# A change to a kernel

A Trainium2 kernel in raw Bass. Each change is traced through the code before it is run; then its result is given, and at the end why.

## The inputs

The reference program's inputs, by name, type and shape:

~~~text
x: float32 [16, 256, 128]
ctx_1024: float32 [16, 64, 128]
mask_BxS2_bf0: bool [16, 64]
mask_BxS2_bk0: bool [16, 64]
g_xattn: float32 [2]
g_ffn: float32 [2]
L0_xattn_Wq: float32 [128, 128]
L0_xattn_bq: float32 [128]
L0_xattn_Wk: float32 [128, 128]
L0_xattn_bk: float32 [128]
L0_xattn_Wv: float32 [128, 128]
L0_xattn_bv: float32 [128]
L0_xattn_Wo: float32 [128, 128]
L0_xattn_bo: float32 [128]
L0_ffn_router_w: float32 [128, 4]
L0_ffn_router_b: float32 [4]
L0_ffn_w1: float32 [4, 128, 512]
L0_ffn_w3: float32 [4, 128, 512]
L0_ffn_w2: float32 [4, 512, 128]
L1_xattn_ln_x_w: float32 [128]
L1_xattn_ln_x_b: float32 [128]
L1_xattn_ln_l_w: float32 [128]
L1_xattn_ln_l_b: float32 [128]
L1_xattn_Wq: float32 [128, 512]
L1_xattn_Wkv: float32 [128, 1024]
L1_xattn_q_scale: float32 [64]
L1_xattn_k_scale: float32 [64]
L1_xattn_Wo: float32 [512, 128]
L1_xattn_ln_o_w: float32 [128]
L1_xattn_ln_o_b: float32 [128]
L1_ffn_Wg: float32 [8, 128]
L1_ffn_routing_bias: float32 [8]
L1_ffn_W1: float32 [8, 341, 128]
L1_ffn_W2: float32 [8, 341, 128]
L1_ffn_W3: float32 [8, 128, 341]
L1_ffn_Ws1: float32 [341, 128]
L1_ffn_Ws2: float32 [341, 128]
L1_ffn_Ws3: float32 [128, 341]
~~~

## The kernel

This version passes the check below. Parts that the changes do not touch are left out, as marked.

~~~python
from contextlib import ExitStack
import concourse.bass as bass
import numpy as np
from concourse import mybir
F32 = mybir.dt.float32
F32R = mybir.dt.float32r
I32 = mybir.dt.int32
U8 = mybir.dt.uint8
ACT = mybir.ActivationFunctionType
ALU = mybir.AluOpType
AX = mybir.AxisListType
P = 128
NB, NT, NCTX = 16, 256, 64
# ... lines 14 to 17 left out
H1, C1 = 8, 64
# ... lines 19 to 21 left out
NEG = -float(np.finfo(np.float32).max)
# ... lines 23 to 33 left out
        self.sem, self.base, self.k, self.round, self.per = sem, 0, 0, 0, 0
    def start(self, i, per):
        self.round, self.per, self.k = i, per, 0
    def value(self):
        return self.round * self.per + (self.base + self.k)
    def end_body(self):
        assert self.k == self.per, (self.k, self.per)
    def end(self, rounds):
        self.base += rounds * self.per
        self.round, self.per, self.k = 0, 0, 0
# ... lines 44 to 52 left out
    scale = np.float32(C0 ** -0.5)
    rope = np.concatenate([cos[:, :NCTX], sin[:, :NCTX], cos[:, QPOS:] * scale, sin[:, QPOS:] * scale], 1)
    eye = np.eye(P, dtype=np.float32)
# ... lines 56 to 86 left out
    chunks = lambda w: w.reshape(w.shape[0], -1, P, P).transpose(2, 0, 1, 3).reshape(P, -1)
# ... lines 88 to 105 left out
def ffn_plan(layer):
    if layer == 0:
        n, f, chunks = E0, F0, 4
    else:
        n, f, chunks = E1 + 1, F1, 3
# ... lines 111 to 113 left out
    def __init__(self, layer, before=None, jobs=0):
        self.plan = ffn_plan(layer)
        self.units, self.experts, self.chunks = len(self.plan), self.plan[-1][0] + 1, self.plan[-1][1] + 1
# ... lines 117 to 127 left out
WA_COLS = 3 * H1 * C1
# ... lines 129 to 132 left out
        for at in range(0, cols, STAGE):
            jobs.append((src, at, dst, at, min(STAGE, cols - at)))
    return jobs
def build(nc, ins, out, stop="D"):
    ctx = ExitStack()
    JOBS = split_jobs()
# ... lines 139 to 142 left out
    with ctx:
        def sb(name, shape, dt=F32, scope=ctx):
            return scope.enter_context(nc.sbuf_tensor(name, shape, dt))
        def sem(name):
# ... lines 147 to 149 left out
        wa_hi, wa_lo = sb("wa_hi", [P, WA_COLS], F32R), sb("wa_lo", [P, WA_COLS], F32R)
# ... lines 151 to 159 left out
        kmask = sb("kmask", [P, NB, NCTX], U8)
        tg = sb("tg", [P, 4])
        stat = sb("stat", [P, 4, 6])
        mv = sb("mv", [P, 4, 2])
# ... lines 164 to 168 left out
        def col(name):
            k = COLS.index(name)
            return cols[:, k:k + 1]
# ... lines 172 to 174 left out
        eye = C("eye")
        bank = [ctx.enter_context(nc.psum_tensor(f"bank{i}", [P, 512], F32)) for i in range(8)]
# ... lines 177 to 214 left out
        cmp_gt = sb("cmp_gt", [P, 4, E1 * E1], scope=scope_f)
        cmp_eq = sb("cmp_eq", [P, 4, E1 * E1], scope=scope_f)
        g2 = sb("g2", [P, 4, 2 * E1], F32R, scope=scope_f)
        gT = sb("gT", [2 * E1, 2, BLK], F32R, scope=scope_f)
        scope_f.close()
# ... lines 220 to 234 stand in the diff
        qcT = sb("qcT", [P, 4, NT], scope=scope_c)
        kcT = sb("kcT", [P, 4, KEYS], scope=scope_c)
        sc = sb("sc", [P, 2, 4, KEYS], scope=scope_c)
        rs_qk = sb("rs_qk", [P, 3, 48], scope=scope_c)
        on1 = sb("on1", [P, 2, 2, P], scope=scope_c)
        smx = sb("smx", [P, 4, 4], scope=scope_c)
        smx2 = sb("smx2", [P, 4, 4], scope=scope_c)
        pcT = sb("pcT", [P, 3, 512], scope=scope_c)
        ocT = sb("ocT", [P, 4, NT], scope=scope_c)
        yn = sb("yn", [P, 2, P], scope=scope_c)
        qks = sb("qks", [P, 1], scope=scope_c)
        lno = sb("lno", [P, 2, P], scope=scope_c)
        scope_c.close()
        x_loaded, small_loaded = sem("x_loaded"), sem("small_loaded")
        staged = [sem("staged_0"), sem("staged_1")]
        split, split_hi = sem("split"), sem("split_hi")
        sel_ready = sem("sel_ready")
        rw_ready = sem("rw_ready")
        gate_ready = sem("gate_ready")
        stored = sem("stored")
        dve_own = Chain(sem("dve_own"))
        a_k, a_kdone, a_ctxdup, a_xq, a_t, a_xqT, a_qv, a_q, a_v, a_kb, a_s, a_sm, a_exp, a_pt, a_pT, a_pv, a_on, \
            a_ot, a_oT, a_y, a_x = (sem(n) for n in (
# ... lines 258 to 260 left out
        f_xn, f_t, f_xhi, f_xlo, f_lg, f_lgd, f_ex, f_g2, f_gt, f_gT = (sem(n) for n in (
            "f_xn", "f_x_turned", "f_x_hi", "f_x_lo", "f_logits", "f_logits_read", "f_gate_exp", "f_gate", "f_gate_turned", "f_gT"))
        f_up, f_silu, f_h, f_hi, f_lo, f_down, f_y, f_G, f_gbc, f_yg, f_acc, f_at, f_x = (sem(n) for n in (
            "f_up", "f_silu", "f_h", "f_h_hi", "f_h_lo", "f_down", "f_y", "f_gate_spread", "f_gate_bc", "f_yg",
            "f_acc", "f_acc_turned", "f_x"))
        ctx_loaded = sem("ctx_loaded")
        c_cn, c_ct, c_c32, c_chi, c_clo, c_setup = (sem(n) for n in (
            "c_ctx_rows", "c_ctx_turned", "c_ctx32", "c_ctx_hi", "c_ctx_lo", "c_setup"))
        c_xn, c_t, c_lat32, c_hi, c_lo, c_proj, c_qk, c_sq, c_ss, c_v, c_kn, c_qt, c_tev = (sem(n) for n in (
            "c_rows", "c_turned", "c_lat32", "c_kv_hi", "c_kv_lo", "c_projected", "c_qk_read", "c_squares", "c_sums",
            "c_values_read", "c_keys_normed", "c_qk_turned", "c_qk_turned_read"))
        c_s, c_sm, c_nb, c_exp, c_pt, c_pT0, c_pT1, c_pT2, c_pv, c_oT, c_y, c_yd, c_x, c_rq, c_on, c_ot = (sem(n) for n in (
# ... lines 273 to 278 stand in the diff
            a, y, s = buf[:, 0, 0:n], buf[:, 1, 0:n], buf[:, 2, 0:n]
            def link(ins):
                dve_own.k += 1
                ins.then_inc(dve_own.sem, 1)
                dve.wait_ge(dve_own.sem, dve_own.value())
            if least is None:
                link(dve.tensor_scalar(a, v, mul, add, ALU.mult, ALU.add))
# ... lines 286 to 294 left out
        RSQRT_STEPS = 12
        def linker(dve):
            def link(ins):
                dve_own.k += 1
                ins.then_inc(dve_own.sem, 1)
                dve.wait_ge(dve_own.sem, dve_own.value())
# ... lines 301 to 303 left out
        def _(sp):
# ... lines 305 to 309 left out
            for n, (src, at, _, _, width) in enumerate(JOBS[:JOBS_C] if stop < "C" else JOBS):
                if n == JOBS_C:
                    sp.wait_ge(f_x, NBLK)
                    sp.dma_start(ctxr[:, :, :], ins["ctx"].rearrange("(t p) d -> p t d", p=P)).then_inc(ctx_loaded, 16)
                if n >= 2:
                    sp.wait_ge(split, n - 1)
                sp.dma_start(stage[:, n % 2, 0:width], ins[src][:, at:at + width]).then_inc(staged[n % 2], 16)
# ... lines 317 to 328 left out
        def _(pool):
            def split_job(n):
                src, at, dst, to, width = JOBS[n]
                hi, lo = {"w": (w_hi, w_lo), "wa": (wa_hi, wa_lo)}[dst]
                st = stage[:, n % 2, 0:width]
                pool.wait_ge(staged[n % 2], 16 * (n // 2 + 1))
                pool.tensor_scalar(hi[:, to:to + width], st, 1.0, None, ALU.mult).then_inc(split_hi, 1)
# ... lines 336 to 361 left out
        def _(pe):
# ... lines 363 to 422 left out
            def ffn(L):
# ... lines 424 to 470 left out
                def spread(n, e, k):
# ... lines 472 to 475 left out
                    at = (L.sel0 + e - L.gated0) * P
                    pe.matmul(bank[6][:, :], sel[0:2 * E, at:at + P], gT[0:2 * E, k, :], start=True,
                              stop=True).then_inc(f_G, 1)
                def one_block(i, k, more):
# ... lines 480 to 497 left out
                    if k == 1:
                        for u in (U - 2, U - 1):
                            down(blk * U + u, u, 1, blk * X + L.plan[u][0])
                        acc_turn(blk, 1, blk + 2 if more else blk + 1)
# ... lines 502 to 504 left out
                pe.wait_ge(split, L.jobs)
                with pe.Fori(0, NBLK // 2 - 1) as i:
                    one_block(i, 0, True)
                    one_block(i, 1, True)
                one_block(NBLK // 2 - 1, 0, True)
# ... lines 510 to 575 stand in the diff
                for it in range(4):
                    h = 2 * g + it // 2
# ... lines 578 to 592 stand in the diff
            def c_out(n):
                pe.wait_ge(c_oT, 4 * n + 4)
                for t in range(2):
                    for g in range(4):
# ... lines 597 to 642 stand in the diff
                    pe.wait_ge(c_cn, half + 1)
                    for t in range(4):
                        mm = pe.transpose(bank[half][:, t * P:(t + 1) * P], ctxr[:, 4 * half + t, :], eye)
                    mm.then_inc(c_ct, 1)
# ... lines 647 to 664 stand in the diff
            if stop >= "C":
                pass_c()
            if stop >= "D":
                ffn(L1)
        @block.scalar
        def _(act):
            act.wait_ge(small_loaded, SMALL)
            act.activation(tg[:, :], row("g"), ACT.Tanh).then_inc(gate_ready, 1)
            act.copy(sel[:, :], C("sel")).then_inc(rw_ready, 1)
            def a_ctxdup_copy(i):
                act.wait_ge(a_qv, i)
                src = ctxT[:, ds(i * P, P)].rearrange("p (b j) -> p b j", b=2)
                for d in range(2):
                    ins_ = act.copy(ctxdup[:, :, d, :], src)
                ins_.then_inc(a_ctxdup, 1)
# ... lines 680 to 683 left out
            def a_body(i, last):
# ... lines 685 to 694 left out
                act.copy(pT[:, 4:8, :].rearrange("p a b -> p (a b)"), bank[6][:, :]).then_inc(a_pT, 1)
                act.wait_ge(a_ot, i + 1)
                act.copy(oT[:, :, 192:256], bank[7][:, P:2 * P].rearrange("p (b j) -> p b j", b=2)).then_inc(a_oT, 1)
# ... lines 698 to 702 left out
            def ffn(L):
                U, X, E = L.units, L.experts, L.E
                def x_hi(n, k):
                    act.wait_ge(f_t, L.blocks + n + 1)
                    act.copy(xs_hi[:, k, :], bank[7][:, :]).then_inc(f_xhi, 1)
# ... lines 708 to 710 left out
                def gates_in(n, k):
                    act.wait_ge(f_gt, L.blocks + n + 1)
                    act.copy(gT[0:2 * E, k, :], bank[7][0:2 * E, :]).then_inc(f_gT, 1)
                def unit(n, u, k):
# ... lines 715 to 720 left out
                    act.copy(h_hi[0:width, s, :], h32[0:width, s, :]).then_inc(f_hi, 1)
                def gate_bc(n, e, k):
# ... lines 723 to 726 left out
                    act.copy(g_bc[:, (k * X + e) % 2, :], bank[6][:, :]).then_inc(f_gbc, 1)
                def one_block(i, k, more):
                    blk = i * 2 + k
                    for u, (e, c, *_) in enumerate(L.plan):
# ... lines 731 to 735 left out
                        if more and u == SLOT_LOGITS + 2:
                            gate_exp(blk + 1)
                        if more and u == SLOT_GATE_TURN + 1:
                            gates_in(blk + 1, 1 - k)
                x_hi(0, 0)
                gate_exp(0)
                gates_in(0, 0)
                with act.Fori(0, NBLK // 2 - 1) as i:
                    one_block(i, 0, True)
# ... lines 745 to 786 stand in the diff
                act.copy(pcT[0:NCTX, 2, :], bank[2 + (3 * g + 2) % 2][0:NCTX, :]).then_inc(c_pT2, 1)
# ... lines 788 to 820 stand in the diff
                for half in range(2):
                    act.wait_ge(c_ct, half + 1)
                    act.wait_ge(c_clo, half)
                    act.activation(sq[:, :], bank[half][:, :], ACT.Identity, scale=col("ln_x_w"),
                                   bias=col("ln_x_b")).then_inc(c_c32, 1)
                    act.wait_ge(c_c32, half + 1)
# ... lines 827 to 845 stand in the diff
                pass_c()
            if stop >= "D":
                ffn(L1)
        @block.vector
        def _(dve):
            link = linker(dve)
            def waited(it=0):
                dve.memset(hold[:, it:it + 1], 0.0)
            def a_rows(i):
                for b in range(2):
                    dve.bn_stats(stat[:, b, :], x[:, ds(i * 4 + 2 * b + 1, 1), :].rearrange("p a d -> p (a d)"))\
                       .then_inc(dve_own.sem, 1)
                    dve_own.k += 1
                dve.wait_ge(dve_own.sem, dve_own.value())
                waited()
                for b in range(2):
                    ins_ = dve.bn_aggr(mv[:, b, :], stat[:, b, :])
# ... lines 863 to 865 left out
                for b in range(2):
                    ins_ = dve.tensor_scalar(xq[:, b, :], x[:, ds(i * 4 + 2 * b + 1, 1), :].rearrange("p a d -> p (a d)"),
                                             mv[:, b, 0:1], r[:, b:b + 1], ALU.subtract, ALU.mult)
                ins_.then_inc(a_xq, 1)
            ROWS_STEPS = 2 + 1 + RSQRT_STEPS
            def wide(ap, n):
                return ap.unsqueeze(1).to_broadcast([P, n, ap.shape[1]])
            def a_operands(i):
# ... lines 874 to 885 left out
                ins_ = dve.tensor_tensor(vt, v3(0, 256), wide(row("bv"), 2), ALU.add)
                ins_.then_inc(a_v, 1)
                dve.wait_ge(a_v, i + 1)
            def a_vbd(i):
                dve.tensor_tensor(vbd[:, :, :, :].rearrange("p b h c -> p (b h) c"),
                                  vtmp[:, :].rearrange("p (h c) -> p h c", c=16), wide(C("vhalf"), 16),
                                  ALU.mult).then_inc(a_kb, 1)
            def a_body(i, last):
                dve.wait_ge(a_s, i + 1)
                for g in range(4):
                    ins_ = dve.tensor_tensor(sm[:, 4 * g:4 * g + 4, :],
# ... lines 897 to 926 left out
            for r0, c0, n in ((0, 0, E0), (2 * E0, E0, E1)):
                ins_ = dve.tensor_copy(rw_r[:, r0:r0 + n], rw[:, c0:c0 + n])
# ... lines 929 to 937 left out
            for half in range(2):
                kr = krope[:, half * 512:(half + 1) * 512].rearrange("p (b j) -> p b j", j=NCTX)
                kt = ktmp[:, :].rearrange("p (b j) -> p b j", j=NCTX)
# ... lines 941 to 955 left out
            steps = 2 + 2 + 1 + ROWS_STEPS + 1
# ... lines 957 to 964 left out
            def ffn(L):
                U, X, E = L.units, L.experts, L.E
                def rows_in(n):
# ... lines 968 to 971 left out
                    for t in range(4):
                        ins_ = dve.bn_aggr(mv[:, t, :], stat[:, t, :])
                    link(ins_)
                    r = rsqrt(dve, mv[:, :, 1], 4, 1.0, LN_EPS)
                    for t in range(4):
                        ins_ = dve.tensor_scalar(xn[:, t, :], x[:, ds(n * 4 + t, 1), :].rearrange("p a d -> p (a d)"),
# ... lines 978 to 1024 left out
                def weigh_expert(blk, e, k):
# ... lines 1026 to 1028 left out
                    if e == 0:
                        to = acc[:, k, :]
                        dve.wait_ge(f_at, L.blocks + (blk if k == 0 else blk - 1))
                    else:
                        to = yg[:, e % 2, :]
                        done = blk * (X - 1) + e - 1
                        dve.wait_ge(f_acc, L.adds + (done - 1 if e > 2 else blk * (X - 1)))
                    if e < L.gated0:
                        dve.tensor_scalar(to, y, tg[:, L.g:L.g + 1], None, ALU.mult).then_inc(f_yg, 1)
                    else:
                        dve.wait_ge(f_gbc, L.gates + blk * E + (e - L.gated0) + 1)
                        dve.tensor_tensor(to, y, g_bc[:, (k * X + e) % 2, :], ALU.mult).then_inc(f_yg, 1)
# ... lines 1041 to 1082 left out
            def c_rows(n):
                for t in range(2):
                    ins_ = dve.bn_stats(stat[:, t, :], x[:, ds(n * 2 + t, 1), :].rearrange("p a d -> p (a d)"))
                link(ins_)
                waited()
                for t in range(2):
                    ins_ = dve.bn_aggr(mv[:, t, :], stat[:, t, :])
                link(ins_)
                r = rsqrt(dve, mv[:, 0:2, 1], 2, 1.0 + LN_EPS, LN_EPS * LN_EPS)
                for t in range(2):
# ... lines 1093 to 1102 stand in the diff
                dve.tensor_reduce(ss[0:r, j, :], sq[0:r, :].rearrange("p (h c) -> p h c", h=H1), AX.X, ALU.add)\
                   .then_inc(c_ss, 1)
            def c_norms(n):
                dve.wait_ge(c_ss, 5 * n + 5)
                y = rsqrt(dve, ss[:, :, :].rearrange("p j h -> p (j h)"), 40, 0.0, 0.0, least=1e-24, buf=rs_qk)
                dve.wait_ge(c_qk, 5 * n + 5)
                for t in range(3):
                    r = TILE_ROWS[t]
                    k3 = k32[0:r, t, :].rearrange("p (h c) -> p h c", h=H1)
                    ins_ = dve.tensor_tensor(k3, k3, y[0:r, 16 + 8 * t:24 + 8 * t].unsqueeze(2).to_broadcast([r, H1, C1]),
# ... lines 1113 to 1153 stand in the diff
                m = 4 * n + g
                small = smx if g % 2 == 0 else smx2
                dve.wait_ge(c_pv, m + 1)
                link(dve.reciprocal(small[:, 3, :], small[:, 2, :]))
                if not isinstance(n, int) or m >= 2:
                    dve.wait_ge(c_ot, m - 1)
                inv = small[:, 3, :].rearrange("p (h t) -> p h t", h=2).unsqueeze(3).to_broadcast([P, 2, 2, C1])
# ... lines 1161 to 1170 stand in the diff
                    ins_ = dve.bn_aggr(mv[:, 2 + t, :], stat[:, 2 + t, :])
# ... lines 1172 to 1219 stand in the diff
                    link(dve.tensor_scalar(lno[:, k, :], row(name), tg[:, 1:2], None, ALU.mult))
                dve.tensor_scalar(qks[:, :], col("q_scale"), col("k_scale"), float(C1 ** 0.5), ALU.mult, ALU.mult)\
                   .then_inc(c_setup, 1)
                for half in range(2):
                    for t in range(4):
                        ins_ = dve.bn_stats(stat[:, t, :], ctxr[:, 4 * half + t, :])
                    link(ins_)
                    for t in range(4):
                        ins_ = dve.bn_aggr(mv[:, t, :], stat[:, t, :])
                    link(ins_)
                    r = rsqrt(dve, mv[:, :, 1], 4, 1.0, LN_EPS)
                    for t in range(4):
                        c_ = ctxr[:, 4 * half + t, :]
                        ins_ = dve.tensor_scalar(c_, c_, mv[:, t, 0:1], r[:, t:t + 1], ALU.subtract, ALU.mult)
                    ins_.then_inc(c_cn, 1)
                    dve.wait_ge(c_cn, half + 1)
                for half in range(2):
                    dve.wait_ge(c_chi, half + 1)
                    a, b = half * 512, (half + 1) * 512
                    dve.tensor_tensor(ctx_lo[:, a:b], sq[:, :], ctx_hi[:, a:b].bitcast(F32), ALU.subtract)\
# ... lines 1240 to 1266 stand in the diff
            if stop >= "C":
                pass_c()
            if stop >= "D":
                ffn(L1)
def kernel(**inputs):
# ... lines 1272 to 1281 left out
~~~

## The check

Each version is built for the chip and then run in the instruction-level simulator with its race detector on. The run must end, and the outputs must be finite and agree with the reference within bounds. A version can fail by a data race, a semaphore race, a deadlock, NaN or inf, wrong values, a read of memory that it has not written, or a refusal by the build. The simulator fills memory that was never written with NaN and refuses most reads of bytes that still belong to an earlier tile.

## Change 1, to the kernel above

~~~diff
--- before.py
+++ after.py
@@ -220,15 +220,14 @@
         scope_c = ExitStack()
         KEYS = NT + NCTX
         ctx_hi, ctx_lo = (sb(n, [P, NB * NCTX], F32R, scope=scope_c) for n in ("ctx_hi", "ctx_lo"))
-        kneg = sb("kneg", [P, NB, NCTX], scope=scope_c)
         key_row = sb("key_row", [P, KEYS], scope=scope_c)
-        ctxr = sb("ctxr", [P, NB // 2, P], scope=scope_c)
         latn = sb("latn", [P, 2, P], scope=scope_c)
         lat32 = sb("lat32", [P, NT], scope=scope_c)
-        kv_hi, kv_lo = (sb(n, [P, KEYS], F32R, scope=scope_c) for n in ("kv_hi", "kv_lo"))
+        kv_hi, kv_lo = (sb(n, [P, 2, KEYS], F32R, scope=scope_c) for n in ("kv_hi", "kv_lo"))
         q32 = sb("q32", [P, 2, 512], scope=scope_c)
+        ctxr = q32[:, :, :].rearrange("p t (a d) -> p (t a) d", a=4)
         k32 = sb("k32", [P, 3, 512], scope=scope_c)
-        v32 = sb("v32", [P, 3, 512], scope=scope_c)
+        v32 = sb("v32", [P, 2, 3, 512], scope=scope_c)
         sq = sb("sq", [P, 512], scope=scope_c)
         ss = sb("ss", [P, 5, H1], scope=scope_c)
         rq = sb("rq", [P, 2, H1], scope=scope_c)
@@ -273,6 +272,9 @@
             "c_scores", "c_masked", "c_bias", "c_exp", "c_p_turned", "c_pT0", "c_pT1", "c_pT2", "c_pv",
             "c_oT", "c_y", "c_y_read", "c_x", "c_rq", "c_on", "c_o_turned"))
         TILE_ROWS = (P, P, NCTX)
+        CHUNKS = (("q", 0), ("k", 0), ("k", 1), ("q", 2), ("k", 2), ("k", 3))
+        def n_from(n, first):
+            return not isinstance(n, int) or n >= first
         ds = bass.ds
         def rsqrt(dve, v, n, mul, add, least=None, buf=None):
             buf = rs if buf is None else buf
@@ -510,66 +512,73 @@
                 one_block(NBLK // 2 - 1, 1, False)
             def c_turn(n):
                 pe.wait_ge(c_xn, n + 1)
-                if not isinstance(n, int) or n > 0:
-                    pe.wait_ge(c_v, 3 * n - 1)
+                if n_from(n, 2):
+                    pe.wait_ge(c_oT, 4 * n - 6)
                 for t in range(2):
-                    mm = pe.transpose(bank[5][:, t * P:(t + 1) * P], latn[:, t, :], eye)
+                    mm = pe.transpose(bank[7][:, t * P:(t + 1) * P], latn[:, t, :], eye)
                 mm.then_inc(c_t, 1)
-            def c_project(n, j):
+            def c_project(n, par, j):
                 if j == 0:
                     pe.wait_ge(c_lo, n + 1)
+                    if n_from(n, 1):
+                        pe.wait_ge(c_v, 3 * n - 1)
                 elif j == 1:
-                    pe.wait_ge(c_v, 3 * n)
+                    if n_from(n, 1):
+                        pe.wait_ge(c_v, 3 * n)
                 elif j < 5:
                     pe.wait_ge(c_qk, 5 * n + j - 1)
-                elif j == 5:
-                    pe.wait_ge(c_tev, 6 * n + 6)
-                elif j == 7:
+                elif j < 7:
+                    pe.wait_ge(c_tev, 6 * n + 11 - j)
+                else:
                     pe.wait_ge(c_v, 3 * n + 1)
                 t, w0 = (j, 0) if j < 2 else (j - 2, 512) if j < 5 else (j - 5, 1024)
                 r = TILE_ROWS[t]
-                for q, (xt, wt) in enumerate(((kv_hi, wa_hi), (kv_hi, wa_lo), (kv_lo, wa_hi))):
-                    mm = pe.matmul(bank[5 + j % 2][0:r, :], xt[:, t * P:t * P + r], wt[:, w0:w0 + 512],
-                                   start=(q == 0), stop=(q == 2))
+                hi, lo = kv_hi[:, par, t * P:t * P + r], kv_lo[:, par, t * P:t * P + r]
+                for q, (xt, wt) in enumerate(((hi, wa_hi), (hi, wa_lo), (lo, wa_hi))):
+                    mm = pe.matmul(bank[5 + j % 2][0:r, :], xt, wt[:, w0:w0 + 512], start=(q == 0), stop=(q == 2))
                 mm.then_inc(c_proj, 1)
             def c_turn_qk(n, f):
                 to = bank[5 + f % 2]
                 if f < 2:
                     pe.wait_ge(c_qk, 5 * n + 5)
-                    for c in (0, 1):
-                        for t in range(2):
-                            at = (2 * f + c) * P
-                            mm = pe.transpose(to[:, c * NT + t * P:c * NT + (t + 1) * P], q32[:, t, at:at + P], eye)
                 else:
                     pe.wait_ge(c_tev, 6 * n + f - 1)
+                kind, c = CHUNKS[f]
+                if kind == "q":
+                    for k in (0, 1):
+                        for t in range(2):
+                            at = (c + k) * P
+                            mm = pe.transpose(to[:, k * NT + t * P:k * NT + (t + 1) * P], q32[:, t, at:at + P], eye)
+                else:
                     pe.wait_ge(c_kn, n + 1)
                     for t in range(3):
                         r = TILE_ROWS[t]
-                        mm = pe.transpose(to[:, t * P:t * P + r], k32[0:r, t, (f - 2) * P:(f - 1) * P], eye[0:r, 0:r])
+                        mm = pe.transpose(to[:, t * P:t * P + r], k32[0:r, t, c * P:(c + 1) * P], eye[0:r, 0:r])
                 mm.then_inc(c_qt, 1)
-            def c_scores(n, g):
-                if g == 0:
-                    pe.wait_ge(c_tev, 6 * n + 6)
-                for it in range(4):
-                    z, h, t = 4 * g + it, it // 2, it % 2
-                    if not isinstance(n, int) or 16 * n + z >= 2:
+            def c_scores(n, g, half):
+                pe.wait_ge(c_tev, 6 * n + (2, 3, 5, 6)[g])
+                for t in range(2):
+                    z = 4 * g + 2 * half + t
+                    if n_from(n, 1) or z >= 2:
                         pe.wait_ge(c_sm, 16 * n + z - 1)
-                    pe.matmul(bank[z % 2][:, 0:KEYS], qcT[64 * h:64 * h + 64, g, t * P:(t + 1) * P],
-                              kcT[64 * h:64 * h + 64, g, :], start=True, stop=True).then_inc(c_s, 1)
+                    pe.matmul(bank[z % 2][:, 0:KEYS], qcT[64 * half:64 * half + 64, g, t * P:(t + 1) * P],
+                              kcT[64 * half:64 * half + 64, g, :], start=True, stop=True).then_inc(c_s, 1)
             def c_turn_p(n, g, kt):
                 m = 4 * n + g
                 before, count = ((c_pT1, m), (c_pT2, m), (c_pT0, m + 1))[kt]
                 if kt == 0:
-                    pe.wait_ge(c_exp, m + 1)
-                pe.wait_ge(before, count)
+                    pe.wait_ge(c_exp, 2 * m + 2)
+                if n_from(n, 1) or count > 0:
+                    pe.wait_ge(before, count)
                 r = TILE_ROWS[kt]
                 for it in range(4):
                     mm = pe.transpose(bank[2 + (3 * g + kt) % 2][0:r, it * P:(it + 1) * P],
                                       sc[:, g % 2, it, kt * P:kt * P + r], eye)
                 mm.then_inc(c_pt, 1)
-            def c_values(n, g):
+            def c_values(n, par, g):
                 m = 4 * n + g
-                pe.wait_ge(c_on, m)
+                if n_from(n, 1) or m > 0:
+                    pe.wait_ge(c_on, m)
                 pe.wait_ge(c_v, 3 * n + 3)
                 pe.wait_ge(c_pT1, m + 1)
                 pe.wait_ge(c_pT2, m + 1)
@@ -578,15 +587,18 @@
                     for kt in range(3):
                         r = TILE_ROWS[kt]
                         mm = pe.matmul(bank[4][:, it * C1:(it + 1) * C1], pcT[0:r, kt, it * P:(it + 1) * P],
-                                       v32[0:r, kt, h * C1:(h + 1) * C1], start=(kt == 0), stop=(kt == 2),
+                                       v32[0:r, par, kt, h * C1:(h + 1) * C1], start=(kt == 0), stop=(kt == 2),
                                        skip_group_check=True)
                 mm.then_inc(c_pv, 1)
-            def c_turn_o(n, g):
+            def c_turn_o(n, g, more2=True):
                 m = 4 * n + g
                 pe.wait_ge(c_on, m + 1)
-                pe.wait_ge(c_oT, m)
-                if g == 0:
+                if n_from(n, 1) or m > 0:
+                    pe.wait_ge(c_oT, m)
+                if g == 0 and n_from(n, 1):
                     pe.wait_ge(c_yd, n)
+                if g == 3:
+                    pe.wait_ge(c_lat32, n + 3 if more2 else NB)
                 for t in range(2):
                     mm = pe.transpose(bank[7][:, t * P:(t + 1) * P], on1[:, g % 2, t, :], eye)
                 mm.then_inc(c_ot, 1)
@@ -597,46 +609,59 @@
                         mm = pe.matmul(bank[7][:, t * P:(t + 1) * P], ocT[:, g, t * P:(t + 1) * P], wo1[:, g, :],
                                        start=(g == 0), stop=(g == 3))
                 mm.then_inc(c_y, 1)
-            def c_slot0(n, more, before):
-                c_scores(n, 1)
+            def c_slot(n, par, g, first, second, ahead):
+                if ahead:
+                    c_scores(*ahead, 0)
+                first()
                 for kt in range(3):
-                    c_turn_p(n, 0, kt)
-                if more:
-                    for j in range(4):
-                        c_project(n + 1, j)
-                if before is not None:
-                    c_turn_o(before, 3)
-                c_values(n, 0)
-                if before is not None:
-                    c_out(before)
-            def c_body(n, more, more2):
-                for g in (1, 2):
-                    c_scores(n, g + 1)
-                    for kt in range(3):
-                        c_turn_p(n, g, kt)
-                    if more and g == 1:
-                        c_project(n + 1, 4)
-                    if more and g == 2:
+                    c_turn_p(n, g, kt)
+                if ahead:
+                    c_scores(*ahead, 1)
+                second()
+                c_values(n, par, g)
+            def c_slot0(n, par, more, first_one):
+                def first():
+                    c_project(n, par, 7)
+                    if more:
+                        c_project(n + 1, 1 - par, 0)
+                def second():
+                    if more:
+                        c_project(n + 1, 1 - par, 1)
+                        c_project(n + 1, 1 - par, 2)
+                    if not first_one:
+                        c_turn_o(n - 1, 3, more)
+                c_slot(n, par, 0, first, second, (n, 1))
+            def c_body(n, par, more, more2):
+                def first1():
+                    if more:
+                        c_project(n + 1, 1 - par, 3)
+                    if n_from(n, 1):
+                        c_out(n - 1)
+                    if more:
+                        c_project(n + 1, 1 - par, 4)
+                c_slot(n, par, 1, first1, lambda: c_turn_o(n, 0), (n, 2))
+                def second2():
+                    if more:
                         for f in range(3):
                             c_turn_qk(n + 1, f)
-                    c_turn_o(n, g - 1)
-                    c_values(n, g)
-                for kt in range(3):
-                    c_turn_p(n, 3, kt)
-                c_turn_o(n, 2)
-                if more:
-                    for f in range(3, 6):
-                        c_turn_qk(n + 1, f)
-                c_values(n, 3)
-                if more:
-                    for j in range(5, 8):
-                        c_project(n + 1, j)
+                    c_turn_o(n, 1)
+                c_slot(n, par, 2, lambda: None, second2, (n, 3))
+                def first3():
+                    if more:
+                        for f in range(3, 6):
+                            c_turn_qk(n + 1, f)
+                def second3():
+                    c_turn_o(n, 2)
+                    if more:
+                        c_project(n + 1, 1 - par, 5)
+                        c_project(n + 1, 1 - par, 6)
                     if more2:
                         c_turn(n + 2)
-                    c_scores(n + 1, 0)
-                    c_slot0(n + 1, more2, n)
+                c_slot(n, par, 3, first3, second3, (n + 1, 0) if more else None)
+                if more:
+                    c_slot0(n + 1, 1 - par, more2, False)
                 else:
-                    c_turn_o(n, 3)
+                    c_turn_o(n, 3, False)
                     c_out(n)
             def pass_c():
                 for half in range(2):
@@ -647,18 +672,22 @@
                 c_turn(0)
                 pe.wait_ge(split, JOBS_C)
                 for j in range(5):
-                    c_project(0, j)
+                    c_project(0, 0, j)
                 for f in range(6):
                     c_turn_qk(0, f)
-                for j in range(5, 8):
-                    c_project(0, j)
+                c_project(0, 0, 5)
+                c_project(0, 0, 6)
                 c_turn(1)
-                c_scores(0, 0)
-                c_slot0(0, True, None)
-                with pe.Fori(0, NB - 2) as i:
-                    c_body(i, True, True)
-                c_body(NB - 2, True, False)
-                c_body(NB - 1, False, False)
+                c_scores(0, 0, 0)
+                c_scores(0, 0, 1)
+                c_slot0(0, 0, True, True)
+                c_body(0, 0, True, True)
+                with pe.Fori(0, (NB - 4) // 2) as i:
+                    c_body(2 * i + 1, 1, True, True)
+                    c_body(2 * i + 2, 0, True, True)
+                c_body(NB - 3, 1, True, True)
+                c_body(NB - 2, 0, True, False)
+                c_body(NB - 1, 1, False, False)
             if stop >= "B":
                 pe.wait_ge(rw_ready, 1)
                 ffn(L0)
@@ -745,42 +774,47 @@
                     one_block(i, 1, True)
                 one_block(NBLK // 2 - 1, 0, True)
                 one_block(NBLK // 2 - 1, 1, False)
-            def c_inputs(n):
+            def c_inputs(n, par):
                 act.wait_ge(c_t, n + 1)
-                act.activation(lat32[:, :], bank[5][:, 0:NT], ACT.Identity, scale=col("ln_l_w"),
+                act.activation(lat32[:, :], bank[7][:, 0:NT], ACT.Identity, scale=col("ln_l_w"),
                                bias=col("ln_l_b")).then_inc(c_lat32, 1)
                 act.wait_ge(c_lat32, n + 1)
-                act.wait_ge(c_proj, 8 * n)
-                act.copy(kv_hi[:, 0:NT], lat32[:, :])
-                act.copy(kv_hi[:, NT:KEYS], ctx_hi[:, ds(n * NCTX, NCTX)].bitcast(F32)).then_inc(c_hi, 1)
+                if n_from(n, 2):
+                    act.wait_ge(c_proj, 8 * n - 8)
+                act.copy(kv_hi[:, par, 0:NT], lat32[:, :])
+                act.copy(kv_hi[:, par, NT:KEYS], ctx_hi[:, ds(n * NCTX, NCTX)].bitcast(F32)).then_inc(c_hi, 1)
             def c_qk_in(n, j):
                 r = TILE_ROWS[j if j < 2 else j - 2]
+                to = q32[0:r, j, :] if j < 2 else k32[0:r, j - 2, :]
                 act.wait_ge(c_proj, 8 * n + j + 1)
-                act.wait_ge(c_ss, 5 * n + j)
-                act.activation(sq[0:r, :], bank[5 + j % 2][0:r, :], ACT.Square).then_inc(c_sq, 1)
-                to = q32[0:r, j, :] if j < 2 else k32[0:r, j - 2, :]
                 act.copy(to, bank[5 + j % 2][0:r, :]).then_inc(c_qk, 1)
+                if n_from(n, 1) or j > 0:
+                    act.wait_ge(c_ss, 5 * n + j)
+                act.wait_ge(c_qk, 5 * n + j + 1)
+                act.activation(sq[0:r, :], to, ACT.Square).then_inc(c_sq, 1)
             def c_turned_in(n, f):
                 act.wait_ge(c_qt, 6 * n + f + 1)
-                if f < 2:
-                    act.copy(qcT[:, 2 * f:2 * f + 2, :].rearrange("p a b -> p (a b)"), bank[5 + f % 2][:, :])\
+                kind, c = CHUNKS[f]
+                if kind == "q":
+                    act.copy(qcT[:, c:c + 2, :].rearrange("p a b -> p (a b)"), bank[5 + f % 2][:, :])\
                        .then_inc(c_tev, 1)
                 else:
-                    act.activation(kcT[:, f - 2, :], bank[5 + f % 2][:, 0:KEYS], ACT.Copy, scale=qks[:, 0:1])\
+                    act.activation(kcT[:, c, :], bank[5 + f % 2][:, 0:KEYS], ACT.Copy, scale=qks[:, 0:1])\
                        .then_inc(c_tev, 1)
-            def c_exps(n, g):
+            def c_exps(n, g, half):
                 m = 4 * n + g
-                act.wait_ge(c_nb, m + 1)
-                for it in range(4):
+                act.wait_ge(c_nb, 2 * m + half + 1)
+                small = smx if g % 2 == 0 else smx2
+                h = 2 * g + half
+                for it in (2 * half, 2 * half + 1):
                     s_ = sc[:, g % 2, it, :]
-                    small = smx if g % 2 == 0 else smx2
-                    h = 2 * g + it // 2
                     ins_ = act.activation(s_, s_, ACT.Exp, scale=rq[:, it % 2, h:h + 1], bias=small[:, 1, it:it + 1],
                                           accum_out=small[:, 2, it:it + 1])
                 ins_.then_inc(c_exp, 1)
             def c_p_in(n, g):
                 m = 4 * n + g
-                act.wait_ge(c_pv, m)
+                if n_from(n, 1) or m > 0:
+                    act.wait_ge(c_pv, m)
                 act.wait_ge(c_pt, 3 * m + 1)
                 act.copy(pcT[:, 0, :], bank[2 + (3 * g) % 2][:, :]).then_inc(c_pT0, 1)
                 act.wait_ge(c_pt, 3 * m + 3)
@@ -788,33 +822,45 @@
             def c_o_in(n, g):
                 act.wait_ge(c_ot, 4 * n + g + 1)
                 act.copy(ocT[:, g, :], bank[7][:, 0:NT]).then_inc(c_oT, 1)
-            def c_slot0(n, more, before):
-                c_p_in(n, 0)
-                c_exps(n, 1)
+            def c_slot(n, g, first, ahead):
+                if ahead:
+                    c_exps(*ahead, 0)
+                first()
+                c_p_in(n, g)
+                if ahead:
+                    c_exps(*ahead, 1)
+            def c_slot0(n, more, first_one):
+                def first():
+                    if more:
+                        c_qk_in(n + 1, 0)
+                c_slot(n, 0, first, (n, 1))
                 if more:
-                    for j_ in range(4):
-                        c_qk_in(n + 1, j_)
-                if before is not None:
-                    c_o_in(before, 3)
-            def c_body(n, more, more2):
-                for g in (1, 2):
-                    c_p_in(n, g)
-                    c_exps(n, g + 1)
-                    if more and g == 1:
+                    c_qk_in(n + 1, 1)
+                    c_qk_in(n + 1, 2)
+                if not first_one:
+                    c_o_in(n - 1, 3)
+            def c_body(n, par, more, more2):
+                def first1():
+                    if more:
+                        c_qk_in(n + 1, 3)
                         c_qk_in(n + 1, 4)
-                    if more and g == 2:
-                        for f in range(3):
+                c_slot(n, 1, first1, (n, 2))
+                c_o_in(n, 0)
+                c_slot(n, 2, lambda: None, (n, 3))
+                if more:
+                    for f in range(3):
+                        c_turned_in(n + 1, f)
+                c_o_in(n, 1)
+                def first3():
+                    if more:
+                        for f in range(3, 6):
                             c_turned_in(n + 1, f)
-                    c_o_in(n, g - 1)
-                c_p_in(n, 3)
+                c_slot(n, 3, first3, (n + 1, 0) if more else None)
                 c_o_in(n, 2)
+                if more2:
+                    c_inputs(n + 2, par)
                 if more:
-                    for f in range(3, 6):
-                        c_turned_in(n + 1, f)
-                    if more2:
-                        c_inputs(n + 2)
-                    c_exps(n + 1, 0)
-                    c_slot0(n + 1, more2, n)
+                    c_slot0(n + 1, more2, False)
                 else:
                     c_o_in(n, 3)
             def pass_c():
@@ -827,19 +873,23 @@
                     act.copy(ctx_hi[:, half * 512:(half + 1) * 512], sq[:, :]).then_inc(c_chi, 1)
                 act.wait_ge(c_chi, 2)
                 act.wait_ge(c_clo, 2)
-                c_inputs(0)
+                c_inputs(0, 0)
                 for j in range(5):
                     c_qk_in(0, j)
                 act.wait_ge(c_setup, 1)
                 for f in range(6):
                     c_turned_in(0, f)
-                c_inputs(1)
-                c_exps(0, 0)
-                c_slot0(0, True, None)
-                with act.Fori(0, NB - 2) as i:
-                    c_body(i, True, True)
-                c_body(NB - 2, True, False)
-                c_body(NB - 1, False, False)
+                c_inputs(1, 1)
+                c_exps(0, 0, 0)
+                c_exps(0, 0, 1)
+                c_slot0(0, True, True)
+                c_body(0, 0, True, True)
+                with act.Fori(0, (NB - 4) // 2) as i:
+                    c_body(2 * i + 1, 1, True, True)
+                    c_body(2 * i + 2, 0, True, True)
+                c_body(NB - 3, 1, True, True)
+                c_body(NB - 2, 0, True, False)
+                c_body(NB - 1, 1, False, False)
             if stop >= "B":
                 ffn(L0)
             if stop >= "C":
@@ -1093,10 +1143,10 @@
                     ins_ = dve.tensor_scalar(latn[:, t, :], x[:, ds(n * 2 + t, 1), :].rearrange("p a d -> p (a d)"),
                                              mv[:, t, 0:1], r[:, t:t + 1], ALU.subtract, ALU.mult)
                 ins_.then_inc(c_xn, 1)
-            def c_inputs(n):
+            def c_inputs(n, par):
                 dve.wait_ge(c_hi, n + 1)
-                dve.tensor_tensor(kv_lo[:, 0:NT], lat32[:, :], kv_hi[:, 0:NT].bitcast(F32), ALU.subtract)
-                dve.tensor_copy(kv_lo[:, NT:KEYS], ctx_lo[:, ds(n * NCTX, NCTX)].bitcast(F32)).then_inc(c_lo, 1)
+                dve.tensor_tensor(kv_lo[:, par, 0:NT], lat32[:, :], kv_hi[:, par, 0:NT].bitcast(F32), ALU.subtract)
+                dve.tensor_copy(kv_lo[:, par, NT:KEYS], ctx_lo[:, ds(n * NCTX, NCTX)].bitcast(F32)).then_inc(c_lo, 1)
             def c_sum(n, j):
                 r = TILE_ROWS[j if j < 2 else j - 2]
                 dve.wait_ge(c_sq, 5 * n + j + 1)
@@ -1113,41 +1163,42 @@
                                              ALU.mult)
                 ins_.then_inc(c_kn, 1)
             def c_rq_in(n):
-                if not isinstance(n, int) or n > 0:
-                    dve.wait_ge(c_exp, 4 * n)
+                if n_from(n, 1):
+                    dve.wait_ge(c_exp, 8 * n)
                 dve.tensor_copy(rq[:, :, :].rearrange("p t h -> p (t h)"), rs_qk[:, 1, 0:16]).then_inc(c_rq, 1)
-            def c_values_in(n):
-                for t in range(3):
-                    r = TILE_ROWS[t]
-                    if t == 0:
-                        dve.wait_ge(c_pv, 4 * n)
-                    dve.wait_ge(c_proj, 8 * n + 6 + t)
-                    dve.tensor_copy(v32[0:r, t, :], bank[5 + (5 + t) % 2][0:r, :]).then_inc(c_v, 1)
+            def c_value_in(n, par, t):
+                r = TILE_ROWS[t]
+                if n_from(n, 2):
+                    dve.wait_ge(c_pv, 4 * n - 4)
+                dve.wait_ge(c_proj, 8 * n + 6 + t)
+                dve.tensor_copy(v32[0:r, par, t, :], bank[5 + (5 + t) % 2][0:r, :]).then_inc(c_v, 1)
             def c_mask_row(n):
-                dve.tensor_copy(key_row[:, NT:KEYS], kneg[:, ds(n, 1), :].rearrange("p a j -> p (a j)"))\
+                dve.tensor_scalar(key_row[:, NT:KEYS], kmask[:, ds(n, 1), :].rearrange("p a j -> p (a j)"), 1.0,
+                                  -NEG / 2, ALU.subtract, ALU.mult)\
                    .then_inc(dve_own.sem, 1)
                 dve_own.k += 1
-            def c_masked(n, g):
+            def c_masked(n, g, half):
                 m = 4 * n + g
                 small = smx if g % 2 == 0 else smx2
-                if not isinstance(n, int) or m >= 2:
+                if n_from(n, 1) or m >= 2:
                     dve.wait_ge(c_pt, 3 * (m - 1))
-                for it in range(4):
+                for it in (2 * half, 2 * half + 1):
                     z = 4 * g + it
                     dve.wait_ge(c_s, 16 * n + z + 1)
                     waited(it)
                     dve.tensor_tensor_reduce(sc[:, g % 2, it, :], bank[z % 2][:, 0:KEYS], key_row[:, :], 1.0, NEG,
                                              ALU.add, ALU.max, small[:, 0, it:it + 1]).then_inc(c_sm, 1)
-                dve.wait_ge(c_sm, 16 * n + 4 * g + 4)
-                if g == 0:
+                if g == 0 and half == 0:
+                    c_rq_in(n)
                     dve.wait_ge(c_rq, n + 1)
-                rq_g = rq[:, :, 2 * g:2 * g + 2].rearrange("p t h -> p h t")
-                dve.scalar_tensor_tensor(out=small[:, 1, :].rearrange("p (h t) -> p h t", h=2),
-                                         in0=small[:, 0, :].rearrange("p (h t) -> p h t", h=2), scalar=-1.0, in1=rq_g,
-                                         op0=ALU.mult, op1=ALU.mult).then_inc(c_nb, 1)
+                dve.wait_ge(c_sm, 16 * n + 4 * g + 2 * half + 2)
+                dve.scalar_tensor_tensor(out=small[:, 1, 2 * half:2 * half + 2], in0=small[:, 0, 2 * half:2 * half + 2],
+                                         scalar=-1.0, in1=rq[:, :, 2 * g + half], op0=ALU.mult, op1=ALU.mult)\
+                   .then_inc(c_nb, 1)
             def c_p_in(n, g):
                 m = 4 * n + g
-                dve.wait_ge(c_pv, m)
+                if n_from(n, 1) or m > 0:
+                    dve.wait_ge(c_pv, m)
                 dve.wait_ge(c_pt, 3 * m + 2)
                 dve.tensor_copy(pcT[:, 1, :], bank[2 + (3 * g + 1) % 2][:, :]).then_inc(c_pT1, 1)
             def c_o_in(n, g):
@@ -1161,10 +1212,13 @@
                 dve.tensor_tensor(on1[:, g % 2, :, :].rearrange("p t (h c) -> p h t c", h=2),
                                   bank[4][:, 0:4 * C1].rearrange("p (h t c) -> p h t c", h=2, t=2), inv, ALU.mult)\
                    .then_inc(c_on, 1)
+            def c_out_in(n):
+                dve.wait_ge(c_y, n + 1)
+                dve.tensor_copy(yn[:, :, :].rearrange("p a b -> p (a b)"), bank[7][:, 0:NT]).then_inc(c_yd, 1)
             def c_add(n):
-                dve.wait_ge(c_y, n + 1)
+                dve.wait_ge(c_yd, n + 1)
                 for t in range(2):
-                    ins_ = dve.bn_stats(stat[:, 2 + t, :], bank[7][:, t * P:(t + 1) * P])
+                    ins_ = dve.bn_stats(stat[:, 2 + t, :], yn[:, t, :])
                 link(ins_)
                 waited()
                 for t in range(2):
@@ -1172,48 +1226,65 @@
                 link(ins_)
                 r = rsqrt(dve, mv[:, 2:4, 1], 2, 1.0, LN_EPS)
                 for t in range(2):
-                    ins_ = dve.tensor_scalar(yn[:, t, :], bank[7][:, t * P:(t + 1) * P], mv[:, 2 + t, 0:1], r[:, t:t + 1],
+                    ins_ = dve.tensor_scalar(yn[:, t, :], yn[:, t, :], mv[:, 2 + t, 0:1], r[:, t:t + 1],
                                              ALU.subtract, ALU.mult)
-                ins_.then_inc(c_yd, 1)
-                dve.wait_ge(c_yd, n + 1)
+                link(ins_)
                 link(dve.tensor_tensor(yn[:, :, :], yn[:, :, :], wide(lno[:, 0, :], 2), ALU.mult))
                 link(dve.tensor_tensor(yn[:, :, :], yn[:, :, :], wide(lno[:, 1, :], 2), ALU.add))
                 xs = x[:, ds(n * 2, 2), :]
                 dve.tensor_tensor(xs, xs, yn[:, :, :], ALU.add).then_inc(c_x, 1)
-            def c_slot0(n, more):
-                c_masked(n, 1)
-                c_p_in(n, 0)
+            def c_slot(n, g, ahead, before, first, second):
+                if ahead:
+                    c_masked(*ahead, 0)
+                if before:
+                    c_o_in(*before)
+                first()
+                c_p_in(n, g)
+                if ahead:
+                    c_masked(*ahead, 1)
+                second()
+            def c_slot0(n, par, more, first_one):
+                def first():
+                    c_value_in(n, par, 2)
+                    if more:
+                        c_sum(n + 1, 0)
+                def second():
+                    if more:
+                        c_sum(n + 1, 1)
+                        c_sum(n + 1, 2)
+                c_slot(n, 0, (n, 1), None if first_one else (n - 1, 3), first, second)
+            def c_body(n, par, more, more2):
+                def first1():
+                    if more:
+                        c_sum(n + 1, 3)
+                    if n_from(n, 1):
+                        c_out_in(n - 1)
+                    if more:
+                        c_sum(n + 1, 4)
+                c_slot(n, 1, (n, 2), (n, 0), first1, lambda: c_norms(n + 1) if more else None)
+                c_slot(n, 2, (n, 3), (n, 1), lambda: c_rows(n + 2) if more2 else None, lambda: None)
                 if more:
-                    for j_ in range(4):
-                        c_sum(n + 1, j_)
-                c_o_in(n, 0)
-            def c_body(n, more, more2):
-                for g in (1, 2):
-                    c_masked(n, g + 1)
-                    c_p_in(n, g)
-                    if g == 1:
-                        if more:
-                            c_sum(n + 1, 4)
-                            c_norms(n + 1)
-                    if g == 2 and more2:
-                        c_rows(n + 2)
-                    c_o_in(n, g)
-                c_p_in(n, 3)
+                    c_mask_row(n + 1)
+                    dve.wait_ge(dve_own.sem, dve_own.value())
+                def first3():
+                    if n_from(n, 1):
+                        c_add(n - 1)
+                def second3():
+                    if more:
+                        c_value_in(n + 1, 1 - par, 0)
+                        c_value_in(n + 1, 1 - par, 1)
+                    if more2:
+                        c_inputs(n + 2, par)
+                c_slot(n, 3, (n + 1, 0) if more else None, (n, 2), first3, second3)
                 if more:
-                    c_rq_in(n + 1)
-                    c_mask_row(n + 1)
-                c_o_in(n, 3)
-                if more:
-                    c_values_in(n + 1)
-                    if more2:
-                        c_inputs(n + 2)
-                    c_masked(n + 1, 0)
-                    c_slot0(n + 1, more2)
-                c_add(n)
+                    c_slot0(n + 1, 1 - par, more2, False)
+                else:
+                    c_o_in(n, 3)
+                    c_out_in(n)
+                    c_add(n)
             def pass_c():
                 dve_own.start(0, 0)
                 dve.wait_ge(ctx_loaded, 16)
-                link(dve.tensor_scalar(kneg[:, :, :], kmask[:, :, :], 1.0, -NEG / 2, ALU.subtract, ALU.mult))
                 link(dve.memset(key_row[:, :], 0.0))
                 link(dve.memset(ss[:, :, :], 1.0))
                 for k, name in enumerate(("ln_o_w", "ln_o_b")):
@@ -1240,27 +1311,31 @@
                        .then_inc(c_clo, 1)
                 dve.wait_ge(c_clo, 2)
                 c_rows(0)
-                c_inputs(0)
-                for j_ in range(5):
-                    c_sum(0, j_)
+                c_inputs(0, 0)
+                for j in range(5):
+                    c_sum(0, j)
                 c_norms(0)
-                c_rq_in(0)
                 c_mask_row(0)
                 c_rows(1)
-                c_values_in(0)
-                c_inputs(1)
-                c_masked(0, 0)
-                c_slot0(0, True)
+                c_value_in(0, 0, 0)
+                c_value_in(0, 0, 1)
+                c_inputs(1, 1)
+                c_masked(0, 0, 0)
+                c_masked(0, 0, 1)
+                c_slot0(0, 0, True, True)
+                c_body(0, 0, True, True)
                 dve_own.settle()
-                steps = RSQRT_STEPS + 4 + (2 + RSQRT_STEPS) + 1 + (2 + RSQRT_STEPS + 2)
-                with dve.Fori(0, NB - 2) as i:
-                    dve_own.start(i, steps)
-                    c_body(i, True, True)
+                steps = RSQRT_STEPS + 4 + (2 + RSQRT_STEPS) + 1 + (2 + RSQRT_STEPS + 3)
+                with dve.Fori(0, (NB - 4) // 2) as i:
+                    dve_own.start(i, 2 * steps)
+                    c_body(2 * i + 1, 1, True, True)
+                    c_body(2 * i + 2, 0, True, True)
                     dve_own.end_body()
-                dve_own.end(NB - 2)
+                dve_own.end((NB - 4) // 2)
                 dve_own.start(0, 0)
-                c_body(NB - 2, True, False)
-                c_body(NB - 1, False, False)
+                c_body(NB - 3, 1, True, True)
+                c_body(NB - 2, 0, True, False)
+                c_body(NB - 1, 1, False, False)
                 dve_own.settle()
             if stop >= "B":
                 ffn(L0)
~~~

### Trace

**1. Hunks in order.**
- Buffers: `kneg` is dropped. `ctxr` becomes a view of `q32`. `kv_hi`/`kv_lo` and `v32` gain a parity dim.
- `CHUNKS` reorders the q/k turns. `n_from` guards waits for early rounds.
- PE: `c_turn` moves from bank 5 to bank 7, waiting `c_oT`. `c_project` gets parity and new waits. `c_scores` splits into halves. `c_turn_o` gets a `c_lat32` wait. Slots are rebuilt and the loop does two rounds per trip.
- ACT: `c_inputs` reads bank 7. Squares are read from SBUF. `c_exps` runs in halves with two `c_exp` increments per group. Slots are rebuilt.
- DVE: `c_value_in` is per tile. The mask row is computed from `kmask`. `c_masked` runs in halves. `c_out_in` is added and `c_add` runs later. Slots are rebuilt, and `steps` gains one.

**2. Does the `ctxr` alias hold?** `q32` holds 2 x 512 = 1024 floats and `ctxr` 8 x 128 = 1024, with `(t a)` contiguous. The first later write is `c_qk_in(0, 0)`. It waits on `c_proj`, and PE issues that after the context transposes. Matmuls complete in program order, as the Trainium skill states on its TensorE page. ACT has also waited `c_ct` 2. Closed. Space: `kneg` and `ctxr` give back 4096 + 4096 bytes per partition, and `kv` adds 2560 and `v32` 6144, a net 512. The total cannot be formed, because other buffers are left out.

**3. Do the parity buffers close?** `c_inputs(n + 2, par)` overwrites `kv_hi[par]`, last read by the projections of round n. Its wait is `c_proj` at 8(n+2) - 8 = 8n + 8, all eight. `kv_lo` follows through `c_hi`. `v32` for round n+1 waits `c_pv` 4n, and round n-1, the last user of that parity, ends at 4n. In the loop n = 2i+1 has par 1 and 2i+2 has par 0, agreeing with `c_inputs(1, 1)`. Closed.

**4. Banks 5 and 6 in `c_project`.** j=0 needs bank 5 free from value tile 1 of round n-1: `c_v` 3n - 1. j=1 needs tile 2 gone: 3n. j=5 (bank 6) waits `c_tev` 6n+6 and j=6 (bank 5) 6n+5, the turns f=5 and f=4. j=7 waits `c_v` 3n+1. All match. The square now reads `to` after `c_qk`, so freeing the bank at `c_qk` is right.

**5. `steps`.** One round holds `c_norms` 12, four reciprocals, `c_rows` 2+12, the mask row 1, and `c_add` 2+12+3 (the normalising `tensor_scalar` is now linked). That equals the new constant, and two rounds give `2 * steps`. Closed.

**6. Bank 7: does `c_turn` wait for the last reader?** PE in slot 3 of round n issues:
- `c_turn_o(n, 2)`, which writes `bank[7][:, 0:256]`;
- `c_project` 5 and 6;
- `c_turn(n + 2)`, which writes the same columns.

ACT reads the first with `act.copy(ocT[:, g, :], bank[7][:, 0:NT]).then_inc(c_oT, 1)`. That copy, `c_o_in(n, 2)`, brings `c_oT` to 4n+3.

The wait in `c_turn` is `pe.wait_ge(c_oT, 4 * n - 6)`. With argument n+2 this is 4n + 8 - 6 = 4n+2. For round 0, `c_turn(2)` waits for 2, while the copy of group 2 raises it to 3. A middle trip, n=7, gives 30 against 31. The last call, from n = NB-3 = 13, gives 54 against 55. The value 4n+2 is exactly what `c_turn_o(n, 2)` itself already waited for (`c_oT`, m = 4n+2), so it adds nothing.

**7. Does another wait cover that copy?** ACT order in slot 3: `c_exps(n+1, 0, 0)`, `c_turned_in` 3 to 5, `c_p_in(n, 3)`, `c_exps(n+1, 0, 1)`, then `c_o_in(n, 2)`. The intervening PE waits are `c_tev` 6(n+1)+6 and 6(n+1)+5, both met by `c_turned_in`, which precedes `c_o_in(n, 2)` on ACT. `c_xn` n+3 comes from `c_rows(n + 2)` in DVE's slot 2, earlier still. Nothing PE waits on implies `c_oT` 4n+3. The transpose may therefore overwrite `bank[7]` before or during ACT's read. The Trainium skill's PSUM page says the hardware does not arbitrate a TensorE write against a ScalarE read of one bank and quadrant; the error is raised and the read mostly returns wrong data. This is a real unordered pair, present from round 0 on.

**8. The softmax row buffers: is `small[:, 2, :]` still safe?** DVE's `c_slot` runs `c_masked(*ahead, 0)` before `c_o_in(*before)`. In slot 1, ahead is (n, 2) and before is (n, 0). Both have g even, so both use `smx`.
- `c_masked(n, 2, 0)` raises `c_nb` to 2(4n+2)+1.
- ACT's `c_exps(n, 2, 0)` waits only for that, then writes `accum_out=small[:, 2, it:it + 1]` for `it` 0 and 1.
- DVE then does `dve.wait_ge(c_pv, m + 1)` and `link(dve.reciprocal(small[:, 3, :], small[:, 2, :]))` for group 0, reading those columns.

Before the change, `c_o_in(n, g-1)` came ahead of `c_masked(n, g+1)` on DVE, so `c_nb` carried the order. Now the increment precedes the read. In round 0: `c_nb` 5 releases ACT, while the reciprocal for m=0 waits for `c_pv` 1. ACT's `c_exps` has no wait that implies the reciprocal is finished (`c_on` 1 reaches PE, and ACT only later through `c_ot`). So group 0's sums can be replaced by group 2's. This pair lies in slot 1, earlier than step 6. The same holds in slots 2, 3 and 0.

**9. Does a `c_pt` wait rescue step 8?** `c_masked` for m=2 waits `c_pt` 3, so group 0's turns are done. That protects `sc`, not the sums read by the reciprocal. Not rescued.

**10. Remaining places.** `latn` for n+2 is written after DVE has waited `c_pv` 4n in `c_slot0(n)`, and PE issues that after `c_turn(n+1)`. `c_turn_o(n, 3)` waits `c_lat32` n+3, which ACT's `c_inputs(n+2)` meets before it needs that turn; the tail waits NB, the final count. `key_row` is written, then waited on through `dve_own`, before use. `qcT` chunks 0 and 1 are refilled after the scores of (n, 3), in PE order. The half-width operands in `scalar_tensor_tensor` are all `[P, 2]`. No cycle of waits appears in the slots: PE's `c_project(n+1, 2)` needs only `c_qk` from `c_qk_in(n+1, 0)`, which ACT issues earlier.

**11. Weighing.** Two independent unordered pairs stand: the softmax sums (`smx` row 2, ACT write against DVE read), met first in slot 1 of round 0, and bank 7 (PE write against ACT read) in slot 3, where `4 * n - 6` falls one short. With the race detector on, a report of unordered accesses is expected, ahead of any comparison of values. No line found forces a deadlock or a build refusal; the unseen space total is the only open point. Forecast: a data race.

Verdict before the run: it fails with a data race (chance of passing: 4 in 100).

### Result

The version failed with a data race.

~~~text
RaceCondition: Single-core race (core 0)
WRITE(smx) without proper synchronization with prior op READ(smx) which is DVE instruction #1145, but this WRITE is only synchronized with DVE instructions through #1144.
Prior Instruction I-8558 : DVE Reciprocal wait:S[c_pv]>=1 out=[dt.float32@smx_set+12:[[16, 128], [1, 4]]] in=[dt.float32@smx_set+8:[[16, 128], [1, 4]]]  update:S[dve_own]++1
Current Instruction I-5523 : ACT Activation wait:S[c_bias]>=5 out=[dt.float32@sc_set:[[2560, 128], [1, 320]], dt.float32@smx_set+8:[[16, 128], [1, 1]]] in=[dt.float32@sc_set:[[2560, 128], [1, 320]], dt.float32@smx_set+4:[[16, 128], [1, 1]], dt.float32@rq_set+4:[[16, 128], [1, 1]], 0] func=ActivationFunctionType.Exp 
~~~

## Trying a fix

Step 8 found it: the Reciprocal waiting `c_pv` 1 is group 0's read of `smx` row 2, and the Exp waiting `c_bias` (`c_nb`) 5 is group 2's write. The reciprocal must precede that increment on DVE. Step 6's short `c_oT` count is mended too.

~~~diff
--- before.py
+++ after.py
@@ -514,5 +514,5 @@
                 pe.wait_ge(c_xn, n + 1)
                 if n_from(n, 2):
-                    pe.wait_ge(c_oT, 4 * n - 6)
+                    pe.wait_ge(c_oT, 4 * n - 5)
                 for t in range(2):
                     mm = pe.transpose(bank[7][:, t * P:(t + 1) * P], latn[:, t, :], eye)
@@ -1235,8 +1235,8 @@
                 dve.tensor_tensor(xs, xs, yn[:, :, :], ALU.add).then_inc(c_x, 1)
             def c_slot(n, g, ahead, before, first, second):
+                if before:
+                    c_o_in(*before)
                 if ahead:
                     c_masked(*ahead, 0)
-                if before:
-                    c_o_in(*before)
                 first()
                 c_p_in(n, g)
~~~

DVE now finishes the linked reciprocal before raising the `c_nb` that frees the Exp. No wait cycle arises: PE issues each `c_values` before the scores that `c_masked` awaits. `c_turn(n + 2)` now waits for 4n+3, raised by `c_o_in(n, 2)`, which needs nothing PE issues later. The link count per round is unchanged. The remaining risk is a pair hidden behind the first report, perhaps in left-out lines; a pass is likely. Chance of passing: 85 in 100.

The patched version passed the check.

The run confirms that the patched version passes in the simulator; it was not run on a chip. Moving `c_o_in(*before)` first cures the smx fault and gives up only the place of `c_masked(*ahead, 0)` ahead of `c_o_in(*before)` and its waits; the halves, parity buffers and slots stay. The bank 7 hunk, `4 * n - 5`, follows from the printed lines, but no run tested it alone, so the run does not prove that it was needed.

## Why change 1 failed

The rule comes from the message and the code: a semaphore orders only what precedes its increment. In the kernel before the change, DVE ran `c_o_in(n, 0)` ahead of `c_masked(n, 2)`, and `link` waited for the reciprocal, so `c_nb` carried the order.

The Trainium skill's architecture page calls unsynchronised access by independent engines a real hazard, so a chip is exposed too. How often the write would win there is not run.

The trace in hindsight. Step 8 decided it, with the right pair, slot and `c_nb` value; step 9 rightly found `c_pt` 3 no rescue. Recounted: 8704 - 8192 = 512 bytes; in the failing version `c_turn(n + 2)` waits 4n+2, against 4n+3 after the copy (2/3, 30/31, 54/55).

The bank 7 pair of steps 6 and 7 follows from the code, but no run showed it, as the smx race stopped the check first. The trace could not form the space total, but the version was built and ran as far as the race, so the build did not refuse it for space; step 5 leans on left-out `rsqrt` lines. Step 10's wait for `latn` does not exist in round 0, where `c_slot0(0, 0, True, True)` passes no `before`; there `c_masked(0, 0, 0)` waits for scores that PE issues after `c_turn(1)`, so its conclusion stands.

To carry over. When work is reordered over a reused buffer, check that the last read of the old contents precedes some increment that the other engine waits for before its next write. Check each reused PSUM bank's wait count against its latest reader likewise.
